# A change to a kernel

A Trainium2 kernel in Tile. Each change is traced through the code before it is run; then its result is given, and at the end why.

## The inputs

From the reference program:

~~~python
kernel_name = 'mk_adj_preln_d2_adj_512_86c548'
def setup_inputs(seed: int = 0):
    np.random.seed(seed)
    _w = jnp.asarray
    def _rec_inputs():
        import jax
        import jax.numpy as jnp
        _gk = jax.random.key(seed)
        x = -0.0003929 + 0.9999 * jax.random.normal(jax.random.fold_in(_gk, 1), (32, 512, 512), jnp.float32)
        _w = (1.0 + jnp.arange(512, dtype=jnp.float32)) ** -0.5
        _w = _w / _w.mean()
        _pij = jnp.clip(0.0078125 * _w[:, None] * _w[None, :], 0.0, 1.0)
        _a = jax.random.uniform(jax.random.fold_in(_gk, 2), (512, 512)) < _pij
        _a = jnp.logical_or(_a, jnp.eye(512, dtype=bool))
        _af = _a.astype(jnp.float32)
        _af = _af * jax.random.uniform(jax.random.fold_in(_gk, 3), (512, 512), jnp.float32, 0.05, 1)
        adj = _af
        return x, adj
    x, adj = _rec_inputs()
    def _L0_gnn_setup():
        import jax, jax.numpy as jnp
        import numpy as np
        B, N, D, O = (8, 4096, 512, 512)
        key = jax.random.key(seed)
        k1, k2, k3, k4 = jax.random.split(key, 4)
        x = jax.random.normal(k1, (B, N, D), dtype=jnp.float32)
        adj = jax.random.uniform(k2, (N, N), dtype=jnp.float32)
        weight = jax.random.normal(k3, (D, O), dtype=jnp.float32) * 0.02
        bias = jax.random.normal(k4, (O,), dtype=jnp.float32) * 0.02
        return {'x': x, 'adj': adj, 'weight': weight, 'bias': bias}
    _L0_gnn_all = _L0_gnn_setup()
    _L0_gnn_in = {k: v for k, v in _L0_gnn_all.items() if k in ('weight', 'bias', )}
    del _L0_gnn_all
    def _L1_gnn_setup():
        import jax, jax.numpy as jnp
        import numpy as np
        B, N, D, H = (4, 2048, 512, 8)
        HD = D // H
        key = jax.random.key(seed)
        ks = jax.random.split(key, 10)
        x = jax.random.normal(ks[0], (B, N, D), dtype=jnp.float32)
        adj = (jax.random.uniform(ks[1], (N, N)) < 0.1).astype(jnp.float32)
        s = 1.0 / np.sqrt(D)
        Wq = jax.random.normal(ks[2], (D, D), dtype=jnp.float32) * s
        Wk = jax.random.normal(ks[3], (D, D), dtype=jnp.float32) * s
        Wv = jax.random.normal(ks[4], (D, D), dtype=jnp.float32) * s
        Wo = jax.random.normal(ks[5], (D, D), dtype=jnp.float32) * s
        bq = jnp.zeros((D,), jnp.float32)
        bk = jnp.zeros((D,), jnp.float32)
        bv = jnp.zeros((D,), jnp.float32)
        bo = jnp.zeros((D,), jnp.float32)
        return {'x': x, 'adj': adj, 'Wq': Wq, 'bq': bq, 'Wk': Wk, 'bk': bk, 'Wv': Wv, 'bv': bv, 'Wo': Wo, 'bo': bo}
    _L1_gnn_all = _L1_gnn_setup()
    _L1_gnn_in = {k: v for k, v in _L1_gnn_all.items() if k in ('Wq', 'bq', 'Wk', 'bk', 'Wv', 'bv', 'Wo', 'bo', )}
    del _L1_gnn_all
    return {
        "x": x,
        "adj": adj,
        "L0_gnn_weight": _L0_gnn_in["weight"],
        "L0_gnn_bias": _L0_gnn_in["bias"],
        "L1_gnn_Wq": _L1_gnn_in["Wq"],
        "L1_gnn_bq": _L1_gnn_in["bq"],
        "L1_gnn_Wk": _L1_gnn_in["Wk"],
        "L1_gnn_bk": _L1_gnn_in["bk"],
        "L1_gnn_Wv": _L1_gnn_in["Wv"],
        "L1_gnn_bv": _L1_gnn_in["bv"],
        "L1_gnn_Wo": _L1_gnn_in["Wo"],
        "L1_gnn_bo": _L1_gnn_in["bo"],
    }
~~~

## The kernel

This version passes the check below. Parts that the changes do not touch are left out, as marked.

~~~python
from contextlib import ExitStack
import concourse.bass as bass
import concourse.tile as tile
from concourse import mybir
from concourse.masks import make_identity
from concourse._compat import with_exitstack
F32 = mybir.dt.float32
I32 = mybir.dt.int32
U32 = mybir.dt.uint32
AF = mybir.ActivationFunctionType
ALU = mybir.AluOpType
AX = mybir.AxisListType
PSUM = bass.MemoryType.PSUM
DRAM = bass.MemoryType.DRAM
P = 128
HD = 64
EPS = 1e-5
NEG = 1e9
R = 3
@with_exitstack
def gnn_two_layers(ctx: ExitStack, tc: tile.TileContext, x, adj, w0, b0, wq, bq, wk, bk, wv, bv, wo, bo, out):
    nc = tc.nc
    B, N, D = x.shape
# ... lines 24 to 112 stand in the diff
        return t[:, 2 * chunks:2 * chunks + 2, cols * half:(cols + 1) * half]
    def sum_a(s, t, i, half=HALF):
        a11, a12, a21, a22 = blk(t, 0, 0, half), blk(t, 1, 0, half), blk(t, 0, 1, half), blk(t, 1, 1, half)
        if i == 0:
            nc.vector.tensor_add(s[:, 0], a21, a22)
        elif i == 1:
            nc.vector.tensor_sub(s[:, 1], s[:, 0], a11)
        elif i == 2:
# ... lines 121 to 134 stand in the diff
                for k in range(2):
                    nc.tensor.matmul(bank[:, m, :], lhs[:, k, m * P:(m + 1) * P], rhs[:, k, :],
                                     start=(first and m == 0 and k == 0), stop=(k == 1), skip_group_check=True)
        u, v, w = None, None, None
        for piece in ("p1", "p5", "u2", "c11", "c22", "c12", "c21"):
            if piece == "p1":
                u = bank = ps_m.tile([P, 2, HALF], F32, name="mm")
                gemm(u, blk(a, 0, 0, half), blk(bt, 0, 0), True)
            elif piece == "p5":
                v = bank = ps_m.tile([P, 2, HALF], F32, name="mm")
                gemm(v, sa[:, 0], sb[:, 0], True)
            elif piece == "u2":
                bank = u
                gemm(u, sa[:, 1], sb[:, 1], False)
            elif piece == "c11":
                w = bank = ps_m.tile([P, 2, HALF], F32, name="mm")
                gemm(w, blk(a, 1, 0, half), blk(bt, 1, 0), True)
            elif piece == "c22":
                bank = u
                gemm(u, sa[:, 2], sb[:, 2], False)
            elif piece == "c12":
                bank = v
                gemm(v, sa[:, 3], blk(bt, 1, 1), False)
            else:
                bank = u
                gemm(u, blk(a, 1, 1, half), sb[:, 3], False)
            meanwhile = yield
            for f in meanwhile or ():
                f()
            take(piece, bank)
    PLACE = {"p1": (0, 0), "p5": (1, 1), "u2": (0, 1), "c11": (0, 0), "c22": (1, 1), "c12": (0, 1), "c21": (1, 0)}
    def take_new(t):
        def take(piece, bank):
            dst = blk(t, *PLACE[piece])
            if piece in ("c11", "c22", "c12"):
                nc.vector.tensor_add(dst, bank, dst)
            else:
                nc.scalar.copy(dst, bank)
        return take
    def take_z(t, b):
        def take(piece, bank):
            i, k = PLACE[piece]
            cols = slice(k * HALF, (k + 1) * HALF)
            dst = t[:, i, cols]
            nc.vector.tensor_add(dst, bank[:, 0, :], dst if piece in ("c11", "c22", "c12") else cvo[:, cols])
            if piece in ("c12", "c21"):
                nc.sync.dma_start(Z[b][i * P:(i + 1) * P, :], t[:, i, :])
        return take
    def take_onto(t):
        def take(piece, bank):
# ... lines 185 to 301 stand in the diff
        if i == 0:
# ... lines 303 to 314 stand in the diff
        nc.sync.dma_start(HS[b].rearrange("(c p) d -> p c d", p=P)[:, c:c + 2, :], H1[b][:, c:c + 2, :])
    def get_h(b):
        HC[b] = work.tile([P, R, D], F32, name="hc")
        for r in range(R):
            nc.gpsimd.indirect_dma_start(
                out=HC[b][:, r, :], out_offset=None, in_=HS[b],
                in_offset=bass.IndirectOffsetOnAxis(ap=listed[:, r:r + 1], axis=0))
    def transpose_h(b, r):
        if r == 0:
            HT[b] = work.tile([P, DC, R * P], F32, name="hT")
        pt = ps_t.tile([P, DC, P], F32, name="pt")
# ... lines 326 to 328 left out
    def hT_sum(b, i):
        if i == 0:
            HTS[b] = work.tile([P, 4, 2, P], F32, name="hTs")
        sum_a(HTS[b], HT[b], i, P)
    def layer1(b):
        Z[b] = dram.tile([R * P, D], F32, name="z")
        zs = work.tile([P, R, D], F32, name="zs")
        bank = ps_m.tile([P, 2, HALF], F32, name="mm")
        flat = bank.rearrange("p a n -> p (a n)")
        for d in range(DC):
            nc.tensor.matmul(flat, HT[b][:, d, 2 * P:3 * P], wvo[:, d, :], start=(d == 0), stop=(d == DC - 1))
            if d % 2 == 1:
                for f in (yield) or ():
                    f()
        nc.vector.tensor_add(zs[:, 2, :], flat, cvo)
        nc.sync.dma_start(Z[b][2 * P:3 * P, :], zs[:, 2, :])
        yield from product(HT[b], HTS[b], wvo, wvo_t, take_z(zs, b), P)
    def finish(b):
        for c in range(C):
            nc.gpsimd.indirect_dma_start(
                out=X[b][:, c, :], out_offset=None, in_=Z[b],
                in_offset=bass.IndirectOffsetOnAxis(ap=place[:, c:c + 1], axis=0), compute_op=ALU.add)
    def store(b):
        for c in range(C):
            nc.sync.dma_start(out[b, c * P:(c + 1) * P, :], X[b][:, c, :])
    def run(steps, work_by_step):
        if steps is None:
            for todo in work_by_step:
                for f in todo:
                    f()
            return
        next(steps)
        for todo in work_by_step:
            try:
# ... lines 363 to 383 stand in the diff
                if 0 <= batch < B:
# ... lines 385 to 391 stand in the diff
            for step, c in ((4, 0), (5, 1), (9, 2), (10, 3)):
# ... lines 393 to 399 stand in the diff
            put(b, 7, lambda b: halves[1].stats(0))
            put(b, 7, lambda b: halves[0].offset())
            put(b, 8, lambda b: halves[0].relu(0))
            put(b, 8, lambda b: halves[1].stats(1))
            put(b, 8, lambda b: halves[1].power())
            put(b, 9, lambda b: halves[0].relu(1))
            put(b, 9, put_h, 0)
            put(b, 9, lambda b: halves[1].offset())
            put(b, 10, lambda b: halves[1].relu(0))
            put(b, 10, lambda b: halves[1].relu(1))
            put(b, 11, put_h, 2)
            put(b - 2, 12, store)
            put(b, 13, get_h)
            for step, i in ((11, 0), (11, 1), (12, 2), (12, 3)):
# ... lines 414 to 440 stand in the diff
    ps_t = ctx.enter_context(tc.tile_pool(name="ps_t", bufs=2, space=PSUM))
# ... lines 442 to 450 stand in the diff
        return t
    def load_row(v, name):
        t = consts.tile([P, D], F32, name=name)
        nc.gpsimd.dma_start(t, bass.AP(tensor=v.tensor, offset=v.offset, ap=[[0, P], [1, D]]))
        return t
    def load_col(v, name):
        t = consts.tile([P, DC], F32, name=name)
        nc.gpsimd.dma_start(t, v.rearrange("(c p) -> p c", p=P))
# ... lines 459 to 470 stand in the diff
        nc.vector.tensor_scalar(mask[:, c, :], mask[:, c, :], 1.0, NEG, op0=ALU.subtract, op1=ALU.mult)
    def norm_relu(src, dst):
        st = small.tile([P, nc.vector.BN_STATS_DIM], F32, name="st")
        nc.vector.bn_stats(st, src)
        mv = small.tile([P, nc.vector.BN_AGGR_DIM], F32, name="mv")
        nc.vector.bn_aggr(mv, st)
        ve = small.tile([P, 1], F32, name="ve")
        nc.vector.tensor_scalar_add(ve, mv[:, 1:2], EPS)
        rstd = small.tile([P, 1], F32, name="rstd")
        nc.gpsimd.tensor_tensor(rstd, ve, mhalf, ALU.pow)
        nc.vector.tensor_scalar(dst, src, mv[:, 0:1], 0.0, op0=ALU.subtract, op1=ALU.max)
        nc.scalar.activation(dst, dst, AF.Copy, scale=rstd)
# ... lines 483 to 494 stand in the diff
        nc.scalar.copy(YT[b][:, d, :], ps)
    def layer0(b, c):
# ... lines 497 to 509 stand in the diff
        nc.vector.tensor_copy(H1T[b][:, :, c * P:(c + 1) * P], pt)
    def query(b, o):
        if o == 0:
            Q[b] = work.tile([P, DC, N], F32, name="q")
        ps = ps_m.tile([P, N], F32, name="mm")
        for d in range(DC):
            nc.tensor.matmul(ps, wq_s[:, d, o * P:(o + 1) * P], H1T[b][:, d, :], start=(d == 0), stop=(d == DC - 1))
        nc.vector.tensor_scalar(Q[b][:, o, :], ps, bq_c[:, o:o + 1], HD ** -0.5, op0=ALU.add, op1=ALU.mult)
    def key(b, o):
        if o == 0:
            K[b] = work.tile([P, DC, N], F32, name="k")
        ps = ps_m.tile([P, N], F32, name="mm")
# ... lines 522 to 524 left out
    def value(b, c):
        if c == 0:
            V[b] = work.tile([P, C, D], F32, name="v")
        ps = ps_m.tile([P, D], F32, name="mm")
# ... lines 529 to 531 left out
    E, PT = {}, {}
# ... lines 533 to 538 left out
    def scores(g):
        b, p, c0 = where(g)
        tiles = []
        for dc, s in TILES:
            c, rows = c0 + dc, slice(s * HD, (s + 1) * HD)
            ps = ps_s.tile([P, N], F32, name="s")
            nc.tensor.matmul(ps, Q[b][rows, p, c * P:(c + 1) * P], K[b][rows, p, :], start=True, stop=True)
            tiles.append(ps)
        for (dc, s), ps in zip(TILES, tiles):
            e = work.tile([P, N], F32, name="e", bufs=7)
            nc.vector.tensor_add(e, ps, mask[:, c0 + dc, :])
            nmax = small.tile([P, 1], F32, name="nmax")
            nc.vector.tensor_reduce(nmax, e, AX.X, ALU.max, negate=True)
            rs = small.tile([P, 1], F32, name="rs")
            nc.scalar.activation(e, e, AF.Exp, bias=nmax, accum_out=rs)
            ri = small.tile([P, 1], F32, name="ri")
            nc.vector.reciprocal(ri, rs)
            nc.vector.tensor_scalar_mul(e, e, ri)
            E[g, dc, s] = e
    def transpose_p(g, dc, s):
# ... lines 559 to 565 stand in the diff
            nc.tensor.transpose(pt[:, k, :], e[:, k * P:(k + 1) * P], ident)
# ... lines 567 to 573 stand in the diff
                h = 2 * p + s
                nc.tensor.matmul(ps[s * HD:(s + 1) * HD, :], V[b][:, k, h * HD:(h + 1) * HD], PT[b, p, s][:, k, :],
                                 start=(k == 0), stop=(k == C - 1))
        nc.scalar.copy(OT[b][:, p, :], ps)
    def project(b, c):
# ... lines 579 to 586 stand in the diff
            plan.setdefault(divmod(first + i, 4), []).append((piece, ahead, i))
    at(0, aggregate, 1)
    at(4, project, -1)
    at(8, lambda b, i: load_x(b), 2, n=1)
    at(8, layer0, 1)
    at(14, transpose_h, 1)
    at(18, query, 1)
    at(22, key, 1)
    at(26, value, 1)
    at(20, ln0, 2)
    for c in range(C):
# ... lines 598 to 623 left out
def kernel(**inputs):
# ... lines 625 to 631 left out
    for name in _INS:
        a = _np.ascontiguousarray(inputs[name])
        arrays[f"in_{name}_dram"] = a
        args.append(nc.dram_tensor(f"in_{name}_dram", a.shape, _mybir.dt.from_np(a.dtype), kind="ExternalInput").ap())
    for i, (shape, dtype) in enumerate(_OUTS):
        dt = _mybir.dt.from_np(_np.dtype(dtype))
        args.append(nc.dram_tensor(f"out_{i}_dram", shape, dt, kind="ExternalOutput").ap())
# ... lines 639 to 643 left out
~~~

## The check

Each version is built for the chip and then run in the instruction-level simulator with its race detector on. The run must end, and the outputs must be finite and agree with the reference within bounds. A version can fail by a data race, a semaphore race, a deadlock, NaN or inf, wrong values, a read of memory that it has not written, or a refusal by the build. The simulator fills memory that was never written with NaN and refuses most reads of bytes that still belong to an earlier tile. Tile gives a tile its slot at its first write; tiles of one tag take their slots in the order in which the code first writes them, while other ready work may be reordered; a deadlock over slots is found when the kernel is built. The race detector takes semaphore waits and drains, with what follows from them, as order. Queue order serves between TensorE's matmuls and transposes, except in the row-tile case below; on another engine it does not order a compute instruction's write after an earlier compute instruction's read, whatever the distance. It also counts as data races, when nothing orders them, two engines on one PSUM bank and 32-partition quadrant, reads included; two matmuls from different row tiles of one tiling mode into one bank and quadrant; and two Pool instructions in which different Q7 cores both read or both write the same 16 partitions, the cores being counted from each operand's start partition. A wait on an engine's compute instruction covers its earlier compute instructions. Most reads of SBUF or PSUM bytes last written under another tensor's name are refused, padding included.

## Change 1, to the kernel above

~~~diff
--- before.py
+++ after.py
@@ -24,89 +24,159 @@
     C = N // P
     DC = D // P
     keep = ctx.enter_context(tc.tile_pool(name="keep", bufs=1))
-    sel = keep.tile([P, C, N], F32, name="sel")
+    def big(name):
+        return keep.tile([P, C, N], F32, name=name)
+    xs, hs = [big(f"x{i}") for i in range(5)], [big(f"h0_{i}") for i in range(2)]
+    adjT, yT, w0_s, sel = big("adjT"), big("yT"), big("w0_s"), big("sel")
+    wv_s, wo_s = xs[3], xs[4]
+    b0_r = keep.tile([P, D], F32, name="b0_r")
     used = keep.tile([P, C], F32, name="used")
     before = keep.tile([P, C], F32, name="before")
+    idx = keep.tile([P, C, 8], U32, name="idx")
     flag = keep.tile([1, 1], I32, name="flag")
-    adjT = keep.tile([P, C, N], F32, name="adjT")
     ident = keep.tile([P, P], F32, name="ident")
     ones = keep.tile([P, P], F32, name="ones")
-    make_identity(nc, ident)
-    nc.gpsimd.memset(ones, 1.0)
-    with ExitStack() as tmp:
+    mhalf = keep.tile([P, C], F32, name="mhalf")
+    kept = dict(xs=xs, hs=hs, adjT=adjT, yT=yT, w0_s=w0_s, sel=sel, wv_s=wv_s, wo_s=wo_s, b0_r=b0_r, used=used,
+                before=before, idx=idx, ident=ident, ones=ones, mhalf=mhalf)
+    with ExitStack() as tmp, tc.manual_schedule():
         look = tmp.enter_context(tc.tile_pool(name="look", bufs=1))
-        ps_l = tmp.enter_context(tc.tile_pool(name="ps_l", bufs=2, space=PSUM))
+        small = tmp.enter_context(tc.tile_pool(name="small0", bufs=4))
+        ps_l = tmp.enter_context(tc.tile_pool(name="ps_l", bufs=1, space=PSUM))
         mask = look.tile([P, C, N], F32, name="mask")
-        nc.sync.dma_start(mask, adj.rearrange("(c p) m -> p c m", p=P))
+        for c in range(C):
+            nc.sync.dma_start(mask[:, c, :], adj[c * P:(c + 1) * P, :])
+            nc.scalar.dma_start(xs[0][:, c, :], x[0, c * P:(c + 1) * P, :])
+        make_identity(nc, ident)
+        nc.gpsimd.memset(ones, 1.0)
+        nc.gpsimd.memset(mhalf, -0.5)
+        wt = [look.tile([P, DC, D], F32, name=f"wt{i}") for i in range(2)]
+        bt = [look.tile([P, DC], F32, name=f"bt{i}") for i in range(2)]
+        for t, v in zip(bt, (bq, bk)):
+            nc.gpsimd.dma_start(t, v.rearrange("(c p) -> p c", p=P))
+        nc.gpsimd.dma_start(b0_r, bass.AP(tensor=b0.tensor, offset=b0.offset, ap=[[0, P], [1, D]]))
+        def load_w(eng, t, w):
+            eng.dma_start(t, w.rearrange("(c p) o -> p c o", p=P))
+        load_w(nc.scalar, wt[0], wq)
+        load_w(nc.sync, wt[1], wk)
+        load_w(nc.scalar, w0_s, w0)
+        if B > 1:
+            load_w(nc.sync, xs[1], x[1])
+        load_w(nc.scalar, wv_s, wv)
+        load_w(nc.sync, wo_s, wo)
+        norms = [Norm(nc, small, mhalf, xs[0], hs[0], [0, 1]), Norm(nc, small, mhalf, xs[0], hs[0], [2, 3])]
+        pts = [ps_l.tile([P, C, P], F32, name=f"pt{m}") for m in range(C)]
+        for c in range(C):
+            for m in range(C):
+                nc.tensor.transpose(pts[m][:, c, :], mask[:, c, m * P:(m + 1) * P], ident)
+            norms[c // 2].stats(c % 2)
+            if c == 1:
+                norms[0].power()
+            if c == 2:
+                norms[0].offset()
+        norms[1].power()
+        for i in range(2):
+            norms[0].relu(i)
+        for m in range(C):
+            eng = (nc.scalar.copy, nc.scalar.copy, nc.vector.tensor_copy, nc.vector.tensor_copy)[m]
+            eng(adjT[:, m, :], pts[m].rearrange("p c q -> p (c q)"))
+        norms[1].offset()
+        for i in range(2):
+            norms[1].relu(i)
         sums = look.tile([P, 4], F32, name="sums")
-        for i, (w, v) in enumerate([(wq, bq), (wk, bk)]):
-            t = look.tile([P, DC, D], F32, name="wt", bufs=2)
-            nc.scalar.dma_start(t, w.rearrange("(c p) o -> p c o", p=P))
-            nc.scalar.activation(t, t, AF.Square, accum_out=sums[:, 2 * i:2 * i + 1])
-            t = look.tile([P, DC], F32, name="bt", bufs=2)
-            nc.gpsimd.dma_start(t, v.rearrange("(c p) -> p c", p=P))
-            nc.scalar.activation(t, t, AF.Square, accum_out=sums[:, 2 * i + 1:2 * i + 2])
-        for m in range(C):
-            pt = ps_l.tile([P, C, P], F32, name="pt")
-            for c in range(C):
-                nc.tensor.transpose(pt[:, c, :], mask[:, c, m * P:(m + 1) * P], ident)
-            nc.scalar.copy(adjT[:, m, :], pt.rearrange("p c q -> p (c q)"))
         top = look.tile([P, C, 8], F32, name="top")
         for c in range(C):
             nc.vector.tensor_scalar(mask[:, c, :], mask[:, c, :], 1.0, NEG, op0=ALU.subtract, op1=ALU.mult)
             nc.vector.max(top[:, c, :], mask[:, c, :])
             nc.vector.tensor_scalar(sel[:, c, :], mask[:, c, :], top[:, c, 0:1], None, op0=ALU.is_equal)
-        picked = ps_l.tile([P, C], F32, name="picked", bufs=1)
-        for m in range(C):
-            for c in range(C):
-                nc.tensor.matmul(picked[:, m:m + 1], sel[:, c, m * P:(m + 1) * P], ones[:, 0:1],
-                                 start=(c == 0), stop=(c == C - 1))
-        nc.vector.tensor_scalar_min(used, picked, 1.0)
-        chunk = ps_l.tile([P, C], F32, name="chunk", bufs=1)
-        nc.tensor.matmul(chunk, ones, used, start=True, stop=True)
-        nc.vector.memset(before[:, 0:1], 0.0)
-        for m in range(1, C):
-            nc.vector.tensor_add(before[:, m:m + 1], before[:, m - 1:m], chunk[:, m - 1:m])
-        rows = look.tile([P, 1], F32, name="rows")
-        nc.vector.tensor_add(rows, before[:, C - 1:C], chunk[:, C - 1:C])
-        nc.vector.tensor_scalar(rows, rows, float(R * P), None, op0=ALU.is_le)
-        total = ps_l.tile([P, 4], F32, name="total", bufs=1)
-        nc.tensor.matmul(total, ones, sums, start=True, stop=True)
-        need = look.tile([P, 1], F32, name="need")
-        nc.vector.tensor_reduce(need, total, AX.X, ALU.add)
-        nc.vector.tensor_scalar(need, need, 130.0, 1000.0, op0=ALU.mult, op1=ALU.add)
+        both = look.tile([P, N], F32, name="both")
+        nc.vector.tensor_add(both, sel[:, 0, :], sel[:, 1, :])
+        for c in range(2, C):
+            nc.vector.tensor_add(both, both, sel[:, c, :])
         gap = look.tile([P, C], F32, name="gap")
         nc.vector.tensor_sub(gap, top[:, :, 0], top[:, :, 1])
         least = look.tile([P, 1], F32, name="least")
         nc.vector.tensor_reduce(least, gap, AX.X, ALU.min)
+        for d in range(DC):
+            ps = ps_l.tile([P, N], F32, name="mm", bufs=2)
+            for m in range(C):
+                nc.tensor.matmul(ps, hs[0][:, m, d * P:(d + 1) * P], adjT[:, m, :], start=(m == 0), stop=(m == C - 1))
+            nc.scalar.copy(yT[:, d, :], ps)
+            if d < 2:
+                nc.scalar.activation(wt[d], wt[d], AF.Square, accum_out=sums[:, 2 * d:2 * d + 1])
+            if d == 2:
+                for i in range(2):
+                    nc.scalar.activation(bt[i], bt[i], AF.Square, accum_out=sums[:, 2 * i + 1:2 * i + 2])
+                few = ps_l.tile([P, 4, C], F32, name="few")
+                for m in range(C):
+                    nc.tensor.matmul(few[:, 0, m:m + 1], both[:, m * P:(m + 1) * P], ones[:, 0:1], start=True, stop=True)
+                nc.vector.tensor_scalar_min(used, few[:, 0, :], 1.0)
+                many = ps_l.tile([P, 4, C], F32, name="many")
+                nc.tensor.matmul(many[:, 0, :], ones, used, start=True, stop=True)
+                nc.tensor.matmul(many[:, 1, :], ones, sums, start=True, stop=True)
+        rows = look.tile([P, 1], F32, name="rows")
+        nc.vector.tensor_reduce(rows, many[:, 0, :], AX.X, ALU.add)
+        nc.vector.tensor_scalar(rows, rows, float(R * P), None, op0=ALU.is_le)
+        need = look.tile([P, 1], F32, name="need")
+        nc.vector.tensor_reduce(need, many[:, 1, :], AX.X, ALU.add)
+        nc.vector.tensor_scalar(need, need, 130.0, 1000.0, op0=ALU.mult, op1=ALU.add)
         sure = look.tile([P, 1], F32, name="sure")
         nc.vector.tensor_tensor(sure, least, need, ALU.is_gt)
         nc.vector.tensor_mul(sure, sure, rows)
-        count = ps_l.tile([1, 1], F32, name="count", bufs=1)
-        nc.tensor.matmul(count, sure, ones[:, 0:1], start=True, stop=True)
-        nc.vector.tensor_copy(flag, count)
+        nc.tensor.matmul(few[0:1, 1, 0:1], sure, ones[:, 0:1], start=True, stop=True)
+        nc.vector.tensor_copy(flag, few[0:1, 1, 0:1])
+        nc.vector.memset(before[:, 0:1], 0.0)
+        for m in range(1, C):
+            nc.vector.tensor_add(before[:, m:m + 1], before[:, m - 1:m], many[:, 0, m - 1:m])
+        for c in range(C):
+            nc.vector.max_index(idx[:, c, :], top[:, c, :], mask[:, c, :])
     single = nc.values_load(flag[0:1, 0:1])
     with tc.If(single > P - 1) as cmp:
-        single_path(tc, x, w0, b0, wv, bv, wo, bo, out, adjT, sel, used, before, ident, ones)
+        single_path(tc, x, bv, bo, out, kept)
     with cmp.Else():
-        general_path(tc, x, adj, w0, b0, wq, bq, wk, bk, wv, bv, wo, bo, out, adjT, sel, ident)
+        general_path(tc, x, adj, wq, bq, wk, bk, bv, bo, out, kept)
+class Norm:
+    def __init__(self, nc, small, mhalf, src, dst, chunks):
+        self.nc, self.small, self.mhalf = nc, small, mhalf
+        self.src, self.dst, self.chunks = src, dst, chunks
+        n = len(chunks)
+        self.mv = small.tile([P, n, nc.vector.BN_AGGR_DIM], F32, name="mv")
+        self.rstd = small.tile([P, n], F32, name="rstd")
+        self.off = small.tile([P, n], F32, name="off")
+    def stats(self, i):
+        st = self.small.tile([P, self.nc.vector.BN_STATS_DIM], F32, name="st")
+        self.nc.vector.bn_stats(st, self.src[:, self.chunks[i], :])
+        self.nc.vector.bn_aggr(self.mv[:, i, :], st)
+    def power(self):
+        n = len(self.chunks)
+        ve = self.small.tile([P, n], F32, name="ve")
+        self.nc.vector.tensor_scalar_add(ve, self.mv[:, :, 1], EPS)
+        self.nc.gpsimd.tensor_tensor(self.rstd, ve, self.mhalf[:, 0:n], ALU.pow)
+    def offset(self):
+        self.nc.vector.scalar_tensor_tensor(self.off, self.mv[:, :, 0], -1.0, self.rstd, op0=ALU.mult, op1=ALU.mult)
+    def relu(self, i):
+        c = self.chunks[i]
+        self.nc.scalar.activation(self.dst[:, c, :], self.src[:, c, :], AF.Relu,
+                                  bias=self.off[:, i:i + 1], scale=self.rstd[:, i:i + 1])
 @with_exitstack
-def single_path(ctx: ExitStack, tc: tile.TileContext, x, w0, b0, wv, bv, wo, bo, out, adjT, sel, used, before,
-                ident, ones):
+def single_path(ctx: ExitStack, tc: tile.TileContext, x, bv, bo, out, kept):
     nc = tc.nc
     B, N, D = x.shape
     C, DC = N // P, D // P
     HALF = N // 2
+    xs, hs, adjT, yT, w0_s, sel, wv_s, wo_s, b0_r, used, before, idx, ident, ones, mhalf = (
+        kept[k] for k in ("xs", "hs", "adjT", "yT", "w0_s", "sel", "wv_s", "wo_s", "b0_r", "used", "before", "idx",
+                          "ident", "ones", "mhalf"))
     consts = ctx.enter_context(tc.tile_pool(name="consts", bufs=1))
-    xpool = ctx.enter_context(tc.tile_pool(name="xpool", bufs=5))
     work = ctx.enter_context(tc.tile_pool(name="work", bufs=1))
     small = ctx.enter_context(tc.tile_pool(name="small", bufs=4))
     ps_m = ctx.enter_context(tc.tile_pool(name="ps_m", bufs=6, space=PSUM))
     ps_t = ctx.enter_context(tc.tile_pool(name="ps_t", bufs=2, space=PSUM))
     dram = ctx.enter_context(tc.tile_pool(name="dram", bufs=3, space=DRAM))
-    X, H0, H0S, YT, H1, HS, HC, HT, HTS, ZS, Z = {}, {}, {}, {}, {}, {}, {}, {}, {}, {}, {}
+    X, H0 = {0: xs[0], 1: xs[1]}, {0: hs[0]}
+    H0S, H1, HS, HC, HT, HTS, Z = {}, {}, {}, {}, {}, {}, {}
     def load_x(b):
-        X[b] = xpool.tile([P, C, D], F32, name="x")
+        X[b] = xs[b % 5]
         for c in range(C):
             nc.sync.dma_start(X[b][:, c, :], x[b, c * P:(c + 1) * P, :])
     def blk(t, chunks, cols, half=HALF):
@@ -121,14 +191,16 @@
             nc.vector.tensor_sub(s[:, 2], a11, a21)
         else:
             nc.vector.tensor_sub(s[:, 3], a12, s[:, 1])
-    def sums_b(eng, t, name):
-        s = consts.tile([P, 4, 2, HALF], F32, name=name)
+    def sum_b(s, t, i):
         b11, b12, b21, b22 = blk(t, 0, 0), blk(t, 0, 1), blk(t, 1, 0), blk(t, 1, 1)
-        eng.tensor_sub(s[:, 0], b12, b11)
-        eng.tensor_sub(s[:, 1], b22, s[:, 0])
-        eng.tensor_sub(s[:, 2], b22, b12)
-        eng.tensor_sub(s[:, 3], b21, s[:, 1])
-        return s
+        if i == 0:
+            nc.vector.tensor_sub(s[:, 0], b12, b11)
+        elif i == 1:
+            nc.vector.tensor_sub(s[:, 1], b22, s[:, 0])
+        elif i == 2:
+            nc.vector.tensor_sub(s[:, 2], b22, b12)
+        else:
+            nc.vector.tensor_sub(s[:, 3], b21, s[:, 1])
     def product(a, sa, bt, sb, take, half=HALF):
         def gemm(bank, lhs, rhs, first):
             for m in range(half // P):
@@ -185,117 +257,84 @@
             dst = blk(t, *PLACE[piece])
             nc.vector.tensor_add(dst, bank, dst)
         return take
-    load_x(0)
-    w0_s = consts.tile([P, DC, D], F32, name="w0_s")
-    nc.sync.dma_start(w0_s, w0.rearrange("(c p) o -> p c o", p=P))
-    b0_r = consts.tile([P, D], F32, name="b0_r")
-    nc.gpsimd.dma_start(b0_r, bass.AP(tensor=b0.tensor, offset=b0.offset, ap=[[0, P], [1, D]]))
-    load_x(1)
-    mhalf = consts.tile([P, C], F32, name="mhalf")
-    nc.gpsimd.memset(mhalf, -0.5)
+    adjT_s, w0_t, wvo_t = (consts.tile([P, 4, 2, HALF], F32, name=n) for n in ("adjT_s", "w0_t", "wvo_t"))
     wvo = consts.tile([P, DC, D], F32, name="wvo")
     cvo = consts.tile([P, D], F32, name="cvo")
+    bv_c = consts.tile([P, DC], F32, name="bv_c")
     listed = consts.tile([P, R], I32, name="listed")
     place = consts.tile([P, C], I32, name="place")
+    pos = consts.tile([P, C], F32, name="pos")
     yTs = sel.rearrange("p c (a n) -> p c a n", a=2)
+    wvT = work.tile([P, DC, D], F32, name="zs")
     def fold_weights():
-        with ExitStack() as tmp:
-            fold = tmp.enter_context(tc.tile_pool(name="fold", bufs=1))
-            wv_s = fold.tile([P, DC, D], F32, name="wv_s")
-            nc.scalar.dma_start(wv_s, wv.rearrange("(c p) o -> p c o", p=P))
-            wo_s = fold.tile([P, DC, D], F32, name="wo_s")
-            nc.scalar.dma_start(wo_s, wo.rearrange("(c p) o -> p c o", p=P))
-            bv_c = fold.tile([P, DC], F32, name="bv_c")
-            nc.gpsimd.dma_start(bv_c, bv.rearrange("(c p) -> p c", p=P))
-            nc.gpsimd.dma_start(cvo, bass.AP(tensor=bo.tensor, offset=bo.offset, ap=[[0, P], [1, D]]))
-            wvT = fold.tile([P, DC, D], F32, name="wvT")
+        for j in range(DC):
+            pt = ps_t.tile([P, DC, P], F32, name="pt")
+            for i in range(DC):
+                nc.tensor.transpose(pt[:, i, :], wv_s[:, i, j * P:(j + 1) * P], ident)
+            nc.scalar.copy(wvT[:, j, :], pt.rearrange("p c q -> p (c q)"))
+            if j % 2 == 1:
+                for f in (yield) or ():
+                    f()
+        for i in range(DC):
+            ps = ps_m.tile([P, D], F32, name="mm")
             for j in range(DC):
-                pt = ps_t.tile([P, DC, P], F32, name="pt")
-                for i in range(DC):
-                    nc.tensor.transpose(pt[:, i, :], wv_s[:, i, j * P:(j + 1) * P], ident)
-                nc.scalar.copy(wvT[:, j, :], pt.rearrange("p c q -> p (c q)"))
-            for i in range(DC):
-                ps = ps_m.tile([P, D], F32, name="mm")
-                for j in range(DC):
-                    nc.tensor.matmul(ps, wvT[:, j, i * P:(i + 1) * P], wo_s[:, j, :], start=(j == 0), stop=(j == DC - 1))
-                nc.scalar.copy(wvo[:, i, :], ps)
-            part = fold.tile([P, D], F32, name="part")
+                nc.tensor.matmul(ps, wvT[:, j, i * P:(i + 1) * P], wo_s[:, j, :], start=(j == 0), stop=(j == DC - 1))
+            for f in (yield) or ():
+                f()
+            nc.scalar.copy(wvo[:, i, :], ps)
+        ps = ps_m.tile([P, D], F32, name="mm")
+        nc.tensor.matmul(ps, ones, part, start=True, stop=True)
+        for f in (yield) or ():
+            f()
+        nc.vector.tensor_add(cvo, ps, cvo)
+    part = work.tile([P, D], F32, name="part")
+    def bias_part(j):
+        if j == 0:
             nc.vector.tensor_scalar_mul(part, wo_s[:, 0, :], bv_c[:, 0:1])
-            for j in range(1, DC):
-                nc.vector.scalar_tensor_tensor(part, wo_s[:, j, :], bv_c[:, j:j + 1], part, op0=ALU.mult, op1=ALU.add)
-            ps = ps_m.tile([P, D], F32, name="mm")
-            nc.tensor.matmul(ps, ones, part, start=True, stop=True)
-            nc.vector.tensor_add(cvo, ps, cvo)
+        else:
+            nc.vector.scalar_tensor_tensor(part, wo_s[:, j, :], bv_c[:, j:j + 1], part, op0=ALU.mult, op1=ALU.add)
+    num = ctx.enter_context(tc.tile_pool(name="num", bufs=1))
+    upper = num.tile([P, P], F32, name="upper")
+    number = num.tile([P, R, P], F32, name="number")
+    row = num.tile([P, C], F32, name="row")
+    hit = num.tile([P, 2, R, P], F32, name="hit")
     def number_rows():
-        with ExitStack() as tmp:
-            num = tmp.enter_context(tc.tile_pool(name="num", bufs=1))
-            upper = num.tile([P, P], F32, name="upper")
-            nc.gpsimd.affine_select(out=upper, in_=ones, compare_op=ALU.is_ge, fill=0.0, base=-1,
-                                    pattern=[[1, P]], channel_multiplier=-1)
-            counts = ps_t.tile([P, DC, P], F32, name="pt")
-            nc.tensor.matmul(counts[:, 0, :], ones, upper, start=True, stop=True)
-            nc.tensor.matmul(counts[:, 1, 0:C], upper, used, start=True, stop=True)
-            nc.tensor.matmul(counts[:, 2, 0:1], upper, ones[:, 0:1], start=True, stop=True)
-            number = num.tile([P, R, P], F32, name="number")
-            for r in range(R):
-                nc.vector.tensor_scalar_add(number[:, r, :], counts[:, 0, :], float(r * P))
-            pos = num.tile([P, C], F32, name="pos")
-            nc.vector.tensor_add(pos, counts[:, 1, 0:C], before)
-            row = num.tile([P, C], F32, name="row")
-            for m in range(C):
-                nc.vector.tensor_scalar_add(row[:, m:m + 1], counts[:, 2, 0:1], float(m * P))
-            hit = num.tile([P, C, R, P], F32, name="hit")
-            for m in range(C):
-                nc.vector.tensor_scalar(hit[:, m], number, pos[:, m:m + 1], used[:, m:m + 1],
-                                        op0=ALU.is_equal, op1=ALU.mult)
-            found = ps_t.tile([P, DC, P], F32, name="pt")
-            for r in range(R):
-                for m in range(C):
-                    nc.tensor.matmul(found[:, 0, r:r + 1], hit[:, m, r, :], row[:, m:m + 1],
-                                     start=(m == 0), stop=(m == C - 1))
-            nc.vector.tensor_copy(listed, found[:, 0, 0:R])
-            spread = ps_t.tile([P, C, P], F32, name="pt")
-            for m in range(C):
-                diag = num.tile([P, P], F32, name="diag", bufs=2)
-                nc.vector.tensor_scalar_mul(diag, ident, pos[:, m:m + 1])
-                nc.tensor.matmul(spread[:, m, :], ones, diag, start=True, stop=True)
-            at = num.tile([P, C], F32, name="at")
-            for c in range(C):
-                nc.vector.tensor_mul(sel[:, c, :], sel[:, c, :], spread.rearrange("p c q -> p (c q)"))
-                nc.vector.tensor_reduce(at[:, c:c + 1], sel[:, c, :], AX.X, ALU.add)
-            nc.vector.tensor_copy(place, at)
-    class Norm:
-        def __init__(self, src, dst, chunks):
-            self.src, self.dst, self.chunks = src, dst, chunks
-            n = len(chunks)
-            self.mv = small.tile([P, n, nc.vector.BN_AGGR_DIM], F32, name="mv")
-            self.rstd = small.tile([P, n], F32, name="rstd")
-            self.off = small.tile([P, n], F32, name="off")
-        def stats(self, i):
-            st = small.tile([P, nc.vector.BN_STATS_DIM], F32, name="st")
-            nc.vector.bn_stats(st, self.src[:, self.chunks[i], :])
-            nc.vector.bn_aggr(self.mv[:, i, :], st)
-        def power(self):
-            n = len(self.chunks)
-            ve = small.tile([P, n], F32, name="ve")
-            nc.vector.tensor_scalar_add(ve, self.mv[:, :, 1], EPS)
-            nc.gpsimd.tensor_tensor(self.rstd, ve, mhalf[:, 0:n], ALU.pow)
-        def offset(self):
-            nc.vector.scalar_tensor_tensor(self.off, self.mv[:, :, 0], -1.0, self.rstd, op0=ALU.mult, op1=ALU.mult)
-        def relu(self, i):
-            c = self.chunks[i]
-            nc.scalar.activation(self.dst[:, c, :], self.src[:, c, :], AF.Relu,
-                                 bias=self.off[:, i:i + 1], scale=self.rstd[:, i:i + 1])
-        def all(self):
-            for i in range(len(self.chunks)):
-                self.stats(i)
-            self.power()
-            self.offset()
-            for i in range(len(self.chunks)):
-                self.relu(i)
+        nc.gpsimd.affine_select(out=upper, in_=ones, compare_op=ALU.is_ge, fill=0.0, base=-1,
+                                pattern=[[1, P]], channel_multiplier=-1)
+        counts = ps_t.tile([P, DC, P], F32, name="pt")
+        nc.tensor.matmul(counts[:, 0, :], ones, upper, start=True, stop=True)
+        nc.tensor.matmul(counts[:, 1, 0:C], upper, used, start=True, stop=True)
+        nc.tensor.matmul(counts[:, 2, 0:1], upper, ones[:, 0:1], start=True, stop=True)
+        for r in range(R):
+            nc.vector.tensor_scalar_add(number[:, r, :], counts[:, 0, :], float(r * P))
+        nc.vector.tensor_add(pos, counts[:, 1, 0:C], before)
+        for m in range(C):
+            nc.vector.tensor_scalar_add(row[:, m:m + 1], counts[:, 2, 0:1], float(m * P))
+        nc.vector.tensor_mul(row, row, used)
+    def list_rows(m):
+        nc.vector.tensor_scalar(hit[:, min(m, 1)], number, pos[:, m:m + 1], row[:, m:m + 1],
+                                op0=ALU.is_equal, op1=ALU.mult)
+        if m > 0:
+            nc.vector.tensor_add(hit[:, 0], hit[:, 0], hit[:, 1])
+    def end_list():
+        found = ps_t.tile([P, DC, P], F32, name="pt")
+        for r in range(R):
+            nc.tensor.matmul(found[:, 0, r:r + 1], hit[:, 0, r, :], ones[:, 0:1], start=True, stop=True)
+        nc.vector.tensor_copy(listed, found[:, 0, 0:R])
+    def places():
+        numbers = num.tile([P, C], I32, name="numbers")
+        nc.vector.tensor_copy(numbers, pos)
+        table = dram.tile([N, 1], I32, name="table", bufs=1)
+        nc.gpsimd.dma_start(table.rearrange("(c p) o -> p (c o)", p=P), numbers)
+        for c in range(C):
+            nc.gpsimd.indirect_dma_start(
+                out=place[:, c:c + 1], out_offset=None, in_=table,
+                in_offset=bass.IndirectOffsetOnAxis(ap=idx[:, c, 0:1], axis=0))
+    def norm(src, dst, chunks):
+        return Norm(nc, small, mhalf, src, dst, chunks)
     def ln0(b):
-        H0[b] = work.tile([P, C, D], F32, name="h0", bufs=2)
-        return Norm(X[b], H0[b], range(C))
+        H0[b] = hs[b % 2]
+        return norm(X[b], H0[b], range(C))
     def add_b0(b, c):
         nc.vector.tensor_add(X[b][:, c, :], X[b][:, c, :], b0_r)
     def h0_sum(b, i):
@@ -303,12 +342,19 @@
             H0S[b] = work.tile([P, 4, 2, HALF], F32, name="h0s")
         sum_a(H0S[b], H0[b], i)
     def yT_sum(b, i):
-        sum_a(yTs, YT[b], i)
+        sum_a(yTs, yT, i)
     def aggregate(b):
-        YT[b] = work.tile([P, DC, N], F32, name="yT")
-        return product(H0[b], H0S[b], adjT, adjT_s, take_new(YT[b]))
+        return product(H0[b], H0S[b], adjT, adjT_s, take_new(yT))
     def layer0(b):
-        return product(YT[b], yTs, w0_s, w0_t, take_onto(X[b]))
+        return product(yT, yTs, w0_s, w0_t, take_onto(X[b]))
+    def layer0_rows(b):
+        for c in range(C):
+            bank = ps_m.tile([P, D], F32, name="mm")
+            for d in range(DC):
+                nc.tensor.matmul(bank, yT[:, d, c * P:(c + 1) * P], w0_s[:, d, :], start=(d == 0), stop=(d == DC - 1))
+            for f in (yield) or ():
+                f()
+            nc.vector.tensor_add(X[b][:, c, :], bank, X[b][:, c, :])
     def put_h(b, c):
         if c == 0:
             HS[b] = dram.tile([N, D], F32, name="hs")
@@ -363,21 +409,9 @@
                 steps.send(todo)
             except StopIteration:
                 return
-    adjT_s = sums_b(nc.vector, adjT, "adjT_s")
-    ln0(0).all()
-    for i in range(4):
-        h0_sum(0, i)
-        add_b0(0, i)
-    w0_t = sums_b(nc.vector, w0_s, "w0_t")
-    run(aggregate(0), [()] * 7)
-    number_rows()
-    for i in range(4):
-        yT_sum(0, i)
-    fold_weights()
-    wvo_t = sums_b(nc.vector, wvo, "wvo_t")
-    if B > 1:
-        ln0(1).all()
     with tc.manual_schedule():
+        nc.gpsimd.dma_start(bv_c, bv.rearrange("(c p) -> p c", p=P))
+        nc.gpsimd.dma_start(cvo, bass.AP(tensor=bo.tensor, offset=bo.offset, ap=[[0, P], [1, D]]))
         for b in range(B + 2):
             todo = [[] for _ in range(23)]
             def put(batch, step, f, *args):
@@ -385,7 +419,7 @@
                     todo[step].append(lambda: f(batch, *args))
             put(b - 2, 1, finish)
             put(b + 2, 2, load_x)
-            for i in range(4):
+            for i in range(4 if b > 0 else 0):
                 put(b + 1, i, h0_sum, i)
             for r in range(R):
                 put(b - 1, 3 + r, transpose_h, r)
@@ -393,7 +427,7 @@
                 put(b + 1, step, add_b0, c)
             if b < B:
                 H1[b] = work.tile([P, C, D], F32, name="h1")
-                halves = [Norm(X[b], H1[b], [0, 1]), Norm(X[b], H1[b], [2, 3])]
+                halves = [norm(X[b], H1[b], [0, 1]), norm(X[b], H1[b], [2, 3])]
             put(b, 6, lambda b: halves[0].stats(0))
             put(b, 6, lambda b: halves[0].stats(1))
             put(b, 6, lambda b: halves[0].power())
@@ -414,27 +448,60 @@
                 put(b - 1, step, hT_sum, i)
             for step, i in ((14, 0), (15, 1), (18, 2), (20, 3)):
                 put(b + 1, step, yT_sum, i)
-            norm = []
-            put(b + 2, 13, lambda b: norm.append(ln0(b)))
+            ahead = []
+            put(b + 2, 13, lambda b: ahead.append(ln0(b)))
             for step, c in ((13, 0), (14, 1), (15, 2), (16, 3)):
-                put(b + 2, step, lambda b, c: norm[0].stats(c), c)
-            put(b + 2, 17, lambda b: norm[0].power())
-            put(b + 2, 18, lambda b: norm[0].offset())
+                put(b + 2, step, lambda b, c: ahead[0].stats(c), c)
+            put(b + 2, 17, lambda b: ahead[0].power())
+            put(b + 2, 18, lambda b: ahead[0].offset())
             for step, c in ((18, 0), (19, 1), (20, 2), (21, 3)):
-                put(b + 2, step, lambda b, c: norm[0].relu(c), c)
-            run(layer0(b) if b < B else None, todo[0:7])
+                put(b + 2, step, lambda b, c: ahead[0].relu(c), c)
+            if b == 0:
+                first = [ln0(1)] if B > 1 else []
+                for c in range(C):
+                    put(0, c, add_b0, c)
+                for step, i in ((0, 0), (0, 1), (0, 2), (1, 3)):
+                    put(0, step, lambda b, i: sum_b(adjT_s, adjT, i), i)
+                for step, c in ((1, 0), (1, 1), (2, 2), (2, 3)):
+                    put(1, step, lambda b, c: first[0].stats(c), c)
+                put(1, 2, lambda b: first[0].power())
+                put(1, 3, lambda b: first[0].offset())
+                for c in range(C):
+                    put(1, 3, lambda b, c: first[0].relu(c), c)
+                for step, i in ((3, 0), (7, 1), (8, 2), (9, 3)):
+                    put(1, step, h0_sum, i)
+                todo[3] += todo[4] + todo[5] + todo[6]
+                put(0, 9, lambda b: number_rows())
+                for m in range(C):
+                    put(0, 10 + m, lambda b, m: list_rows(m), m)
+                put(0, 13, lambda b: end_list())
+                put(0, 14, lambda b: places())
+                for step, i in ((15, 0), (16, 1), (16, 2), (17, 3)):
+                    put(0, step, lambda b, i: sum_b(w0_t, w0_s, i), i)
+                for j in range(DC):
+                    put(0, 17 + j // 2, lambda b, j: bias_part(j), j)
+                todo[20] += todo[21] + todo[22]
+                run(layer0_rows(0), todo[0:4])
+            else:
+                run(layer0(b) if b < B else None, todo[0:7])
             run(aggregate(b + 1) if b + 1 < B else None, todo[7:14])
-            run(layer1(b - 1) if 0 <= b - 1 < B else None, todo[14:23])
+            if b == 0:
+                run(fold_weights(), todo[14:21])
+                for i in range(4):
+                    sum_b(wvo_t, wvo, i)
+            else:
+                run(layer1(b - 1) if b - 1 < B else None, todo[14:23])
 @with_exitstack
-def general_path(ctx: ExitStack, tc: tile.TileContext, x, adj, w0, b0, wq, bq, wk, bk, wv, bv, wo, bo, out, adjT, mask, ident):
+def general_path(ctx: ExitStack, tc: tile.TileContext, x, adj, wq, bq, wk, bk, bv, bo, out, kept):
     nc = tc.nc
     B, N, D = x.shape
     H = D // HD
     C = N // P
     DC = D // P
     assert N == 512 and D == 512 and DC == H // 2
+    xs, hs, adjT, yT, w0_s, mask, wv_s, wo_s, b0_r, ident = (
+        kept[k] for k in ("xs", "hs", "adjT", "yT", "w0_s", "sel", "wv_s", "wo_s", "b0_r", "ident"))
     consts = ctx.enter_context(tc.tile_pool(name="consts", bufs=1))
-    xpool = ctx.enter_context(tc.tile_pool(name="xpool", bufs=3 * C))
     work = ctx.enter_context(tc.tile_pool(name="work", bufs=2))
     small = ctx.enter_context(tc.tile_pool(name="small", bufs=5))
     ps_s = ctx.enter_context(tc.tile_pool(name="ps_s", bufs=4, space=PSUM))
@@ -442,9 +509,9 @@
     ps_m = ctx.enter_context(tc.tile_pool(name="ps_m", bufs=2, space=PSUM))
     X = {}
     def load_x(b):
-        for c in range(C):
-            X[b, c] = xpool.tile([P, D], F32, name="x")
-            nc.sync.dma_start(X[b, c], x[b, c * P:(c + 1) * P, :])
+        X[b] = xs[b % 3]
+        for c in range(C):
+            nc.sync.dma_start(X[b][:, c, :], x[b, c * P:(c + 1) * P, :])
     def load_w(w, name):
         t = consts.tile([P, DC, D], F32, name=name)
         nc.sync.dma_start(t, w.rearrange("(c p) o -> p c o", p=P))
@@ -459,12 +526,9 @@
         return t
     load_x(0)
     nc.scalar.dma_start(mask, adj.rearrange("(c p) m -> p c m", p=P))
-    b0_r = load_row(b0, "b0_r")
-    w0_s = load_w(w0, "w0_s")
     wq_s, bq_c = load_w(wq, "wq_s"), load_col(bq, "bq_c")
     wk_s, bk_c = load_w(wk, "wk_s"), load_col(bk, "bk_c")
-    wv_s, bv_r = load_w(wv, "wv_s"), load_row(bv, "bv_r")
-    wo_s, bo_r = load_w(wo, "wo_s"), load_row(bo, "bo_r")
+    bv_r, bo_r = load_row(bv, "bv_r"), load_row(bo, "bo_r")
     mhalf = consts.tile([P, 1], F32, name="mhalf")
     nc.gpsimd.memset(mhalf, -0.5)
     for c in range(C):
@@ -483,12 +547,12 @@
     H0, YT, H1, H1T, Q, K, V, OT = {}, {}, {}, {}, {}, {}, {}, {}
     def ln0(b, c):
         if c == 0:
-            H0[b] = work.tile([P, C, D], F32, name="h0", bufs=1)
-        norm_relu(X[b, c], H0[b][:, c, :])
-        nc.gpsimd.tensor_add(X[b, c], X[b, c], b0_r)
+            H0[b] = hs[0]
+        norm_relu(X[b][:, c, :], H0[b][:, c, :])
+        nc.gpsimd.tensor_add(X[b][:, c, :], X[b][:, c, :], b0_r)
     def aggregate(b, d):
         if d == 0:
-            YT[b] = work.tile([P, DC, N], F32, name="yT", tag="yh", bufs=1)
+            YT[b] = hs[1]
         ps = ps_m.tile([P, N], F32, name="mm")
         for m in range(C):
             nc.tensor.matmul(ps, H0[b][:, m, d * P:(d + 1) * P], adjT[:, m, :], start=(m == 0), stop=(m == C - 1))
@@ -497,13 +561,13 @@
         ps = ps_m.tile([P, D], F32, name="mm")
         for d in range(DC):
             nc.tensor.matmul(ps, YT[b][:, d, c * P:(c + 1) * P], w0_s[:, d, :], start=(d == 0), stop=(d == DC - 1))
-        nc.vector.tensor_add(X[b, c], ps, X[b, c])
+        nc.vector.tensor_add(X[b][:, c, :], ps, X[b][:, c, :])
         H1[b, c] = work.tile([P, D], F32, name="h1", bufs=C)
-        norm_relu(X[b, c], H1[b, c])
-        nc.gpsimd.tensor_add(X[b, c], X[b, c], bo_r)
+        norm_relu(X[b][:, c, :], H1[b, c])
+        nc.gpsimd.tensor_add(X[b][:, c, :], X[b][:, c, :], bo_r)
     def transpose_h(b, c):
         if c == 0:
-            H1T[b] = work.tile([P, DC, N], F32, name="h1T", tag="yh", bufs=1)
+            H1T[b] = hs[1]
         pt = ps_t.tile([P, DC, P], F32, name="pt")
         for d in range(DC):
             nc.tensor.transpose(pt[:, d, :], H1[b, c][:, d * P:(d + 1) * P], ident)
@@ -559,7 +623,7 @@
         b, p, c0 = where(g)
         c = c0 + dc
         if c == 0:
-            PT[b, p, s] = work.tile([P, C, N], F32, name="pT", bufs=3)
+            PT[b, p, s] = work.tile([P, C, N], F32, name="pT", bufs=2)
         e = E.pop((g, dc, s))
         pt = ps_t.tile([P, C, P], F32, name="pt")
         for k in range(C):
@@ -567,7 +631,7 @@
         nc.scalar.copy(PT[b, p, s][:, :, c * P:(c + 1) * P], pt)
     def attend(b, p):
         if p == 0:
-            OT[b] = work.tile([P, DC, N], F32, name="oT", bufs=1)
+            OT[b] = yT
         ps = ps_m.tile([P, N], F32, name="mm")
         for k in range(C):
             for s in range(2):
@@ -579,8 +643,8 @@
         ps = ps_m.tile([P, D], F32, name="mm")
         for d in range(DC):
             nc.tensor.matmul(ps, OT[b][:, d, c * P:(c + 1) * P], wo_s[:, d, :], start=(d == 0), stop=(d == DC - 1))
-        nc.vector.tensor_add(X[b, c], ps, X[b, c])
-        nc.sync.dma_start(out[b, c * P:(c + 1) * P, :], X[b, c])
+        nc.vector.tensor_add(X[b][:, c, :], ps, X[b][:, c, :])
+        nc.sync.dma_start(out[b, c * P:(c + 1) * P, :], X[b][:, c, :])
     plan = {}
     def at(first, piece, ahead, n=4):
         for i in range(n):
~~~

### Trace

1. The hunks, in order.
 - Preamble: `keep` now holds `xs` (5), `hs` (2), `adjT`, `yT`, `w0_s`, `sel`, `b0_r`, `idx`, `mhalf`. `look` runs under `manual_schedule`, with PSUM tags `pt0..pt3`, `mm`, `few`, `many`. `Norm` moves to module level.
 - `single_path`: X, H0, yT and the weights are aliases of kept tiles; `sums_b` becomes the stepwise `sum_b`.
 - Setup: `fold_weights` becomes a generator; `number_rows` is split into `number_rows`, `list_rows`, `end_list`, `places`; `wvT` takes tag `zs`.
 - Layer 0: `layer0_rows` is new, and `yT` is one tile.
 - Loop: the work before the loop is removed and placed in `todo` lists when `b == 0`.
 - `general_path`: X, H0, YT, H1T, OT and three weights alias kept tiles; `pT` goes from 3 buffers to 2.

2. PSUM in `look`: `pt0..pt3` take 4 banks, `mm` 2, `few` 1, `many` 1, which is 8. The Trainium skill gives 8 banks per partition, so it fits exactly. `few` and `many` hold only groups with `start=True, stop=True`. A later start in the bank clears bits and not data, so `used` and `rows` read intact columns. Closed.

3. Space. `keep` is 11 × 8192 + 2048 + 1024 plus small tiles, about 93.4 kB. In `single_path`, `consts` adds about 34 KiB, `work` about 42 KiB and `num` about 5 KiB, so the total stays well below 208 KiB. In `general_path` the printed tiles are `consts` 20.6 kB, `work` 49152 + 8192 + 14336 + 16384 = 88064 and `small` about 1.1 kB. That gives about 203.2 kB of about 212,800 bytes. Closed for the printed tiles.

4. Are all of `sums` written before `nc.tensor.matmul(many[:, 1, :], ones, sums, ...)`? d = 0 writes column 0, d = 1 writes column 2, and d = 2 writes columns 1 and 3 before the matmul. All four are there. `few[0:1, 1, 0:1]` is written after `used` was read. Closed by the `if d == 2` block.

5. Does `layer0_rows` match its work lists? It yields for c = 0..3 and `todo[0:4]` has four lists. `run` does `next`, then four sends, and the fourth ends in StopIteration. The line `todo[3] += todo[4] + todo[5] + todo[6]` keeps steps 4 to 6. `halves[0].stats(0)` and `stats(1)` come from step 6 and run during c = 3, when rows 0 and 1 of `X[0]` are already summed. `add_b0(1, 0)` from step 4 lands behind `first[0].relu(c)` in the list, so X[1] is normalised before the bias is added. Closed.

6. Does `aggregate(1)` have its sums? `h0_sum(1, 0)` runs in `todo[3]` after the four relus, so `H0S[1]` exists when `product` is called. `next` issues p1; `todo[7]` does sum 1; p5 reads `sa[:, 0]`; `todo[8]` does sum 2; u2 reads `sa[:, 1]`; `todo[9]` does sum 3. c22 and c12 come later. `adjT_s` is complete after step 1. Closed.

7. `fold_weights` yields at j = 1 and j = 3, four times over i and once at the end: seven, against `todo[14:21]`. Steps 21 and 22 are folded into 20. `wv_s` is `xs[3]`, next loaded by `load_x(3)` at b = 1; `wo_s` is `xs[4]`, loaded at b = 2. Both are read only at b = 0. `part` is complete in step 18, before the last matmul. Closed.

8. `yTs` is a view of `sel`. Its old reader, the placement code, is gone: `places` reads `idx` and `pos`. `yT_sum(1, 0)` at step 14 overwrites `sel` after `look` has used it. Closed.

9. Who writes `listed` before its first read? The only writer is `end_list`: `nc.vector.tensor_copy(listed, found[:, 0, 0:R])`. The reader is `get_h`: `in_offset=bass.IndirectOffsetOnAxis(ap=listed[:, r:r + 1], axis=0)`. Formerly `number_rows()` ran before the loop. Now both go into lists at b = 0, so the order within step 13 decides.

10. `todo[13]` at b = 0, built by hand. `put` does `todo[step].append(...)`. The first line in the loop body that names step 13 is `put(b, 13, get_h)`, so `get_h(0)` is entry 0. Next come `ahead.append(ln0(2))` and `ahead[0].stats(0)`. Only then does the `if b == 0:` block run: `put(0, 10 + m, ...)` with m = 3 appends `list_rows(3)`, and `put(0, 13, lambda b: end_list())` appends the writer last. The list is therefore get_h, ln0, stats, list_rows(3), end_list.

11. Could something reverse it? `product` runs `for f in meanwhile or (): f()`, front to back, with `todo[13]` as its seventh list. The loop is under `tc.manual_schedule()`, and dependencies come from the access history in code order. The gather of batch 0 thus precedes the copy, and the copy becomes a write after that read. No write of `listed` appears in any earlier step: `number_rows` at step 9 writes `upper`, `number`, `pos` and `row`, and `list_rows` writes `hit`. All three trips, r = 0, 1, 2, read columns that nothing has written. From b = 1 on, `listed` is filled.

12. What does that read meet? `listed` is an I32 tile of `consts` whose first write comes later, so it has neither a slot from a write nor data when the gather is traced. If it is given an address, the bytes are the simulator's fill or an earlier tile's (the `look` pool has been freed), and the row offsets are meaningless for a 512-row table. Every variant is a read of unwritten or foreign memory.

13. `place` has the same shape of question. `places` runs at step 14 of b = 0, and `finish(0)` at step 1 of b = 2, so the writer is first. `pos` and `idx` are also earlier. Closed.

14. `general_path`: `YT` and `H1T` share `hs[1]` and follow code order: aggregate 0–3, layer0 8–11, transpose 14–17, value to 29. `load_x(b + 2)` at 8 comes after `project(b - 1)` at 4–7 on the same `xs`. Whether two `pT` buffers suffice depends on where `attend` stands, and those lines are left out; no finding rests on it.

15. Weighing. Banks, space, generator counts and aliases close. The fault in steps 9 to 12 is fixed by the append order and is the same on every schedule: batch 0 gathers rows through `listed` before `end_list` has written it. The forecast is a refused or invalid read of never-written memory. A refusal while building, because the tile has no slot at the read, is the less likely label for the same fault.

Verdict before the run: it reads memory that it has not written, or goes out of bounds (chance of passing: 4 in 100).

### Result

The version read memory that it had not written, or went out of bounds.

~~~text
RuntimeError: Attempt to read data for sbuf tensor listed_283 (id: 56) accessed memory that's uninitialized
~~~

## Trying a fix

Steps 9 to 12 found it: "listed_283" is the tile `listed`, uninitialized because entry 0 of `todo[13]`, `get_h(0)`, reads it before `end_list` writes it. At b = 0 the gather must be appended behind `end_list`, which itself needs `list_rows(3)`.

~~~diff
--- before.py
+++ after.py
@@ -444,5 +444,6 @@
             put(b, 11, put_h, 2)
             put(b - 2, 12, store)
-            put(b, 13, get_h)
+            if b > 0:
+                put(b, 13, get_h)
             for step, i in ((11, 0), (11, 1), (12, 2), (12, 3)):
                 put(b - 1, step, hT_sum, i)
@@ -476,4 +477,5 @@
                     put(0, 10 + m, lambda b, m: list_rows(m), m)
                 put(0, 13, lambda b: end_list())
+                put(0, 13, get_h)
                 put(0, 14, lambda b: places())
                 for step, i in ((15, 0), (16, 1), (16, 2), (17, 3)):
~~~

At b = 0 step 13 now runs `list_rows(3)`, `end_list`, then `get_h(0)`, so all three columns of `listed` are written before the gathers. Both `put_h` calls stand at steps 9 and 11, and `transpose_h(0, r)` reads `HC[0]` only from step 3 of b = 1. No space or yield count changes. The risk left is a second fault, such as a race or a wrong index in the new table gather of `places`, that the first one hid. Chance of passing: 82 in 100.

The patched version passed the check.

The run confirms that the gather of batch 0 reads `listed` only after `end_list` has written it, and shows no second fault in the build or the simulator; the patched version was not run on a chip. The patch cures the fault and keeps the whole change. Batch 0 gives up only the gather's earlier place within step 13. That `transpose_h` is what reads `HC[0]` was a guess at left-out lines.

## Why change 1 failed

The deciding rule, that most reads of a tile before its first write are refused, comes from the check and the message. The order comes from the code: a wait that Tile adds here can hold a read behind an earlier write, but not behind one that the code places after it. Before the change `number_rows()` wrote `listed` ahead of the loop, which protected the same `get_h` line. A chip would be harmed too: batch 0 would gather rows by whatever bytes stood there (not run).

The trace in hindsight. Steps 9 to 11 decided it. Step 1's line on the loop is too broad: the work of `ln0(0)` and `aggregate(0)` went to the preamble, and `sum_b(wvo_t, wvo, i)` runs after `fold_weights`, so not all the removed work is in `todo` lists. Recounted and matching: 8 PSUM banks, 11 × 8192 in `keep`, 88064 in the general path's `work`, seven yields in `fold_weights`, four in `layer0_rows`. Step 12 left open whether the read would be refused for want of a slot; the message settles it as an uninitialized read in the simulator. Step 14 left the two `pT` buffers open because the placement of `attend` is not printed; the patched version keeps them and builds, so they bring no deadlock over slots. The message names a tile of `single_path`, so with these inputs the run takes that path and does not exercise `pT`. Step 13's closing of `place` also holds in the patched version, where `places` stays at step 14.

To carry over. When setup that ran before a loop is moved into per-step work lists, write out the shared list in append order and check that each tile's first writer stands before its first reader, especially where both carry the same step number.
